# A change to a kernel

A Trainium2 kernel in raw Bass. Each change is traced through the code before it is run; then its result is given, and at the end why.

## The inputs

From the reference program:

~~~python
kernel_name = 'mk_flamingo_gated_d1_seqx_r8_6d6b5d'
~~~

The reference program's inputs, by name, type and shape:

~~~text
x: float32 [4, 256, 256]
ctx_1024: float32 [4, 256, 128]
g_xattn: float32 [1]
g_ffn: float32 [1]
L0_xattn_Wq: float32 [128, 128]
L0_xattn_bq: float32 [128]
L0_xattn_Wk: float32 [128, 128]
L0_xattn_bk: float32 [128]
L0_ffn_rw1: float32 [256, 128]
L0_ffn_rw2: float32 [128, 8]
L0_ffn_w1: float32 [8, 256, 1024]
L0_ffn_b1: float32 [8, 1024]
L0_ffn_w2: float32 [8, 1024, 256]
L0_ffn_b2: float32 [8, 256]
~~~

## The kernel

This version passes the check below. Parts that the changes do not touch are left out, as marked.

~~~python
import concourse.bass as bass
from concourse import mybir
from contextlib import ExitStack
P = 128
B, L, D = 4, 256, 256
C = 128
TOK = B * L
T = TOK // P
N_EXP, HID, TOPK = 8, 1024, 2
DC = D // P
HC = HID // P
RH = 128
EPS = 1e-5
BLOCKS = (TOPK * TOK + N_EXP + N_EXP * (P - 1)) // P
SLOTS = 1 << (BLOCKS * P - 1).bit_length()
ROWS_X = 1 + TOK + N_EXP
ZERO_TOKEN = 1 + TOK
SECOND = 2 * TOK
ROWS_Y = SECOND + TOK + 1
SKIP = 8 * TOK
QPE = 4
QUARTERS = QPE * N_EXP
QW = D * HID // P // 2
# ... lines 24 to 29 stand in the diff
C_LT = C_DESC + N_EXP
C_THR = C_LT + N_EXP * (N_EXP + 1)
C_BLK = C_THR + N_EXP
# ... lines 33 to 39 stand in the diff
    ACT = mybir.ActivationFunctionType
    X = mybir.AxisListType.X
    ctx = ExitStack()
    with ctx:
        def sb(name, shape, dt):
            return ctx.enter_context(nc.sbuf_tensor(name, shape, dt))
        def sem(name):
# ... lines 47 to 52 stand in the diff
        w1_hi, w1_lo = [w[:, :, :].rearrange("p (e q) n -> p e q n", q=QPE) for w in (w_hi, w_lo)]
        w2_hi, w2_lo = [w[:, :, :].rearrange("p (e j q) (c n) -> p e j (q c) n", j=2, q=2, n=D) for w in (w_hi, w_lo)]
        stage = sb("stage", [P, RING, QW], F32)
        w1_words = [w[:, :, :].bitcast(mybir.dt.int32).rearrange("p (e q) n -> p e (q n)", q=QPE) for w in (w_hi, w_lo)]
        FETCH_SLOT = QUARTERS % RING
# ... lines 58 to 64 stand in the diff
        cf = sb("cf", [P, T, C], F32)
        cfT = sb("cfT", [P, TOK], F32)
        qT = sb("qT", [P, TOK], F32)
        kT = sb("kT", [P, TOK], F32)
        prob = sb("prob", [P, 2, 2, L], F32)
# ... lines 70 to 75 left out
        lnx_flat = lnx[:, :, :].rearrange("p t n -> p (t n)")
# ... lines 77 to 83 left out
        prob_of = [prob[:, 0, :, :], prob[:, 1, :, :]] + [
            cf_flat[:, 2 * L * u:2 * L * u + 2 * L].rearrange("p (j n) -> p j n", j=2) for u in range(2)]
        b1r_s = sb("b1r_s", [HC * N_EXP, P], F32)
        b1r = b1r_s[:, :]
# ... lines 88 to 94 stand in the diff
        eps = sb("eps", [P, 1], F32)
        pull = sb("pull", [P, T], F32)
        bns = sb("bns", [P, T, 6], F32)
# ... lines 98 to 106 left out
        identb = sb("identb", [P, P], BF16)
        upper16 = sb("upper16", [P, P], F16)
        ones16 = sb("ones16", [P, P], F16)
        iota16 = sb("iota16", [P, P], F16)
# ... lines 111 to 136 left out
        gidx = sb("gidx", [P, BLOCKS], I32)
        yidx = sb("yidx", [P, BLOCKS], I32)
        yt2 = sb("yt2", [P, BLOCKS], F32)
        gcol = sb("gcol", [P, 4], I32)
        ycol = sb("ycol", [P, 2], I32)
        held = sb("held", [P, N_EXP + 4], F32)
        held_v = sb("held_v", [P, 1], F32)
        warm = sb("warm", [P, 3], F32)
        z = sb("z", [P, T], F32)
# ... lines 146 to 152 stand in the diff
        h_hi = cf[:, :, :].rearrange("p t n -> p (t n)").bitcast(F16).rearrange(
            "p (u c n) -> p u c n", u=2, c=HC)
# ... lines 155 to 160 stand in the diff
        scratch = bank[6]
        lg2, sc, dlg2 = [scratch[:, TE * n:TE * n + TE].rearrange("p (t e) -> p t e", t=T) for n in range(3)]
        at = 3 * TE
        pick = scratch[:, at:at + TOPK * T].rearrange("p (k t) -> p k t", k=TOPK)
        slot, r_i = [scratch[:, at + n * TOPK * T:at + (n + 1) * TOPK * T].bitcast(I32) for n in (1, 2)]
        r_f = scratch[:, at + 3 * TOPK * T:at + 4 * TOPK * T]
# ... lines 167 to 172 stand in the diff
        thr = cst[:, C_THR:C_THR + N_EXP]
        eend = cst[:, C_END:C_END + N_EXP]
# ... lines 175 to 180 stand in the diff
        in_router, in_bias = sem("in_router"), sem("in_bias")
        in_w = [sem(f"in_w{r}") for r in range(RING)]
        hi_ready, lo_pool, lo_dve = sem("hi_ready"), sem("lo_pool"), sem("lo_dve")
        v_step = sem("v_step")
        small_ready, zero_ready, zero_sent = sem("small_ready"), sem("zero_ready"), sem("zero_sent")
        filler_ready = sem("filler_ready")
        var_ready, std_ready = sem("var_ready"), sem("std_ready")
        tg_ready = sem("tg_ready")
        tr_w, tr_ctx = sem("tr_w"), sem("tr_ctx")
        wT_ready, ctxT_a, ctxT_v = sem("wT_ready"), sem("ctxT_a"), sem("ctxT_v")
        q_done, k_done, q_ready, k_ready = sem("q_done"), sem("k_done"), sem("q_ready"), sem("k_ready")
        rinv_ready = sem("rinv_ready")
        energy, max_ready, exp_ready, prob_ready = sem("energy"), sem("max_ready"), sem("exp_ready"), sem("prob_ready")
        tr_ln, tr_p, probT_ready = sem("tr_ln"), sem("tr_p"), sem("probT_ready")
        lnT_v, lnT_a = sem("lnT_v"), sem("lnT_a")
        mixed, x2_ready, xn_ready = sem("mixed"), sem("x2_ready"), sem("xn_ready")
        tr_xn, xnT_ready, xnT_v, rh_done, rh_ready, logits = sem("tr_xn"), sem("xnT_ready"), sem("xnT_v"), sem("rh_done"), sem("rh_ready"), sem("logits")
        high_ready, split_ready = sem("high_ready"), sem("split_ready")
        table_sent = [sem("table_sent0"), sem("table_sent1")]
        choice_ready, counted, onehot_ready, rest_ready, codes_done, index_ready, eb_ready = [
            sem(n) for n in ("choice_ready", "counted", "onehot_ready", "rest_ready", "codes_done", "index_ready",
                             "eb_ready")]
        yidx_ready = sem("yidx_ready")
        elg_ready, hh_ready, hi_pool = sem("elg_ready"), sem("hh_ready"), sem("hi_pool")
        w1_fetched = [sem("w1_fetched0"), sem("w1_fetched1")]
        gcol_ready, ycol_ready = sem("gcol_ready"), sem("ycol_ready")
        gathered = [sem(f"gathered{s}") for s in range(4)]
        used_ready = sem("used_ready")
# ... lines 209 to 216 stand in the diff
        def high_done(q):
            mine = [k for k in range(q + 1) if (k in POOL_HIGHS) == (q in POOL_HIGHS)]
            return (hi_pool if q in POOL_HIGHS else hi_ready), len(mine)
# ... lines 220 to 224 left out
        def wait_weights(engine, q):
            for dve in (False, True):
                mine = [k for k in range(q + 1) if by_dve(k) == dve]
                if mine:
                    engine.wait_ge(*low_done(mine[-1]))
        FIRST_DEV, SECOND_DEV = (1, 3), (2, 4, 5, 6)
        JN = BLOCKS // 2
        LEAST = (TOPK * TOK + N_EXP + P - 1) // P
        LEAST_LAST, LEAST_ODD = (LEAST - 1) // 2, LEAST // 2
        def count(engine, col, least, most):
            return engine.value_load(used_i[0:1, col:col + 1], min_val=0, max_val=most - least) + least
        def last_pair(engine):
            return count(engine, 0, LEAST_LAST, JN - 1)
        def odd_blocks(engine):
# ... lines 239 to 244 stand in the diff
            return isinstance(i, int) and i < NS
        def xg_slot(i, u):
            return i % 4 if static(i) else u
# ... lines 248 to 250 left out
        def scattered_by(i, u):
            if static(i):
                return scattered[Y_SLOT[i]], 16 * (i // 4 + 1)
            return scattered[u], 8 * (i - u) - 16
        def slot_free(engine, i, u):
            if not static(i):
                engine.wait_ge(scattered[u], 8 * (i - u) - 32)
            elif i >= 4:
                engine.wait_ge(scattered[Y_SLOT[i]], 16)
# ... lines 260 to 265 left out
        def _(sp):
            sp.dma_start(cst[:, :], consts).then_inc(in_cst, 16)
            sp.dma_start(cf[:, :, :], ctx_in.rearrange("b (p j) c -> p b j c", p=P)).then_inc(in_ctx, 16)
# ... lines 269 to 271 left out
            sp.dma_start(b1r, b1.rearrange("e (c p) -> (e c) p", p=P)).then_inc(in_bias, 16)
            sp.dma_start(rw1_s[:, :, :], rw1.rearrange("(d p) n -> p d n", p=P)).then_inc(in_router, 16)
            sp.dma_start(rw2_s[:, :], rw2).then_inc(in_router, 16)
            for q in range(QUARTERS):
                if q >= RING:
                    sp.wait_ge(*high_done(q - RING))
                    sp.wait_ge(*low_done(q - RING))
                if q == 16:
                    sp.wait_ge(gathered[0], 16)
                e, half = q // QPE, q % 2
                if q % QPE < 2:
                    src = w1[e, P * half:P * half + P, :]
                    dst = stage[:, q % RING, :]
                else:
                    src = w2[e, HID // 2 * half:HID // 2 * (half + 1), :].rearrange("(c p) n -> p c n", p=P)
# ... lines 287 to 293 stand in the diff
                    sp.wait_ge(h_done, 4 * j + 2 * u - 2)
                for h in range(2):
                    sp.dma_start(w1f[:, u, h, :].bitcast(I32).unsqueeze(1),
                                 w1_words[h][:, bass.ds(e, 1), 0:QW]).then_inc(w1_fetched[u], 16)
            sp.wait_ge(eb_ready, 1)
            wait_weights(sp, QUARTERS - 3)
            fetch_w1(JS, 0)
# ... lines 301 to 325 stand in the diff
        @block.gpsimd
        def _(pool):
            wait = pool.wait_ge
            def lows(a, b):
                for q in range(a, b):
                    if by_dve(q):
                        continue
                    wait(*high_done(q))
# ... lines 334 to 337 left out
            def own(a, b):
                for q in range(a, b):
                    wait(in_w[q % RING], 16 * (q // RING + 1))
                    nc.gpsimd.tensor_copy(w_hi[:, q, :], stage[:, q % RING, :]).then_inc(hi_pool, 1)
                    lows(q, q + 1)
            def token_low(b):
                wait(high_ready, b + 1)
                hi_p, lo_p = split[b][:, :, 0:D], split[b][:, :, D:2 * D].bitcast(BF16)
                nc.gpsimd.tensor_tensor(out=lo_p, in0=lnx[:, 2 * b:2 * b + 2, :], in1=hi_p,
                                        op=ALU.subtract).then_inc(split_ready, 1)
            def hold(n):
                nc.gpsimd.tensor_tensor(out=held[:, n:n + 1], in0=cst[:, 0:1], in1=cst[:, 0:1], op=ALU.add)
            def gather(i, u):
# ... lines 351 to 353 left out
                else:
                    nc.gpsimd.tensor_copy(gcol[:, s:s + 1], gidx[:, bass.ds(i, 1)]).then_inc(gcol_ready, 1)
                    wait(gcol_ready, i - NS + 1)
                    hold(NS + 2 + u)
                    rows = gcol[:, s:s + 1]
                nc.gpsimd.indirect_dma_start(
                    out=xg[:, s, :], out_offset=None, in_=x_table,
                    in_offset=bass.IndirectOffsetOnAxis(ap=rows, axis=0)).then_inc(gathered[s], 16)
            def refill(i, u, freed, landed):
                wait(tr_x, freed + 1)
                wait(gathered[xg_slot(i, u)], landed)
                gather(i, u)
            def put(i, u):
                slot_free(pool, i, u)
                if static(i):
                    rows = yidx[:, i:i + 1]
                else:
                    nc.gpsimd.tensor_copy(ycol[:, u:u + 1], yidx[:, bass.ds(i, 1)]).then_inc(ycol_ready, 1)
                    wait(ycol_ready, i - NS + 1)
                    rows = ycol[:, u:u + 1]
                wait(y_ready, i + 1)
                hold(i if static(i) else NS + u)
                nc.gpsimd.indirect_dma_start(
# ... lines 377 to 384 stand in the diff
            lows(8, 10)
            wait(index_ready, 1)
            wait(zero_sent, 32)
            for u in range(2):
                wait(table_sent[u], 32)
# ... lines 390 to 396 left out
            wait(yidx_ready, 1)
# ... lines 398 to 404 left out
            wait(index_ready, 2)
# ... lines 406 to 408 left out
            put(4, 0)
            put(5, 1)
            def pair(j):
                for u in range(2):
# ... lines 413 to 434 stand in the diff
                    nc.scalar.activation(w_hi[:, q, :], stage[:, q % RING, :], ACT.Copy).then_inc(hi_ready, 1)
            act.wait_ge(zero_ready, 1)
            act.dma_start(x_table[0:1, :], zrow[0:1, :]).then_inc(zero_sent, 16)
            act.dma_start(x_table[ZERO_TOKEN:ROWS_X, :], zrow).then_inc(zero_sent, 16)
            nc.scalar.activation(warm[:, 0:1], eps[:, :], ACT.Sqrt)
            act.wait_ge(tr_ctx, 2)
            nc.scalar.activation(cfT[:, 512:1024].rearrange("c (b p j) -> c b j p", b=2, j=2),
                                 bank[2][:, :].rearrange("c (b j p) -> c b j p", b=2, j=2), ACT.Copy).then_inc(ctxT_a, 1)
            def project(h):
                act.wait_ge(q_done, h + 1)
                nc.scalar.activation(qT[:, 512 * h:512 * h + 512], bank[3 + h][:, :], ACT.Identity,
                                     bias=bqk[:, 0:1]).then_inc(q_ready, 1)
                act.wait_ge(k_done, h + 1)
                nc.scalar.activation(kT[:, 512 * h:512 * h + 512], bank[5 + h][:, :], ACT.Identity,
                                     bias=bqk[:, 1:2]).then_inc(k_ready, 1)
# ... lines 450 to 455 left out
            def shares(b):
                act.wait_ge(rinv_ready, b + 1)
                for j in range(2):
                    last = nc.scalar.activation(diag[:, b, j, :], ident, ACT.Copy,
                                                scale=rinv[:, 2 * b + j:2 * b + j + 1])
# ... lines 461 to 547 left out
            def gelu_half(i, u, e, half):
# ... lines 549 to 554 left out
                last.then_inc(gelu_done, 1)
            def hidden_high(i, u, half):
                act.wait_ge(gelu_done, 2 * i + half + 1)
                if half == 0 and i > 1:
                    act.wait_ge(y_done, i - 1)
                nc.scalar.activation(h_hi[:, u, 4 * half:4 * half + 4, :],
                                     bank[(0 if u == 0 else 6) + half][:, :].rearrange("p (c n) -> p c n", n=P),
                                     ACT.Copy).then_inc(hh_ready, 1)
# ... lines 563 to 569 left out
            jl, used = last_pair(act), used_blocks(act)
            def gelus(i, u):
                e = act.value_load(eb[0:1, bass.ds(i, 1)], min_val=0, max_val=N_EXP - 1)
                for half in range(2):
                    gelu_half(i, u, e, half)
            with act.Fori(JS, JN - 1) as j:
                with act.If(j < jl):
# ... lines 577 to 584 stand in the diff
            def step(ins):
                steps[0] += 1
                ins.then_inc(v_step, 1)
                dve.wait_ge(v_step, steps[0])
            def low(q):
                dve.wait_ge(*high_done(q))
                nc.vector.tensor_tensor(out=w_lo[:, q, :], in0=stage[:, q % RING, :], in1=w_hi[:, q, :],
                                        op=ALU.subtract).then_inc(lo_dve, 1)
# ... lines 593 to 595 left out
            nc.vector.memset(cb[:, :], 1.0).then_inc(zero_ready, 1)
# ... lines 597 to 611 left out
            def maxima(b):
                dve.wait_ge(energy, b + 1)
                nc.vector.tensor_reduce(out=nmax[:, 2 * b:2 * b + 2],
                                        in_=bank[e_bank[b]][:, :].rearrange("p (j n) -> p j n", j=2),
                                        axis=X, op=ALU.max, negate=True).then_inc(max_ready, 1)
# ... lines 617 to 715 left out
            nc.vector.tensor_tensor(out=M16[:, T - 1:2 * T - 1, :], in0=E16[:, 0, :, :], in1=second,
                                    op=ALU.add).then_inc(choice_ready, 1)
# ... lines 718 to 727 left out
            with nc.allow_low_precision(reason="whole numbers below 2 ** 12, one of them above 0"):
                step(nc.vector.tensor_reduce(out=slot, in_=sprod.rearrange("p k t e -> p (k t) e"),
                                             axis=X, op=ALU.add))
            step(nc.vector.tensor_scalar(r_i, slot, P - 1, None, ALU.bitwise_and))
            step(nc.vector.tensor_copy(r_f, r_i))
# ... lines 733 to 739 stand in the diff
                                        in1=r_f[:, k:k + FOUR].unsqueeze(2).broadcast_to(kf),
                                        op=ALU.is_equal).then_inc(onehot_ready, 1)
            dve.wait_ge(codes_done, 1)
            first = bank[0][:, 0:N_EXP]
            step(nc.vector.tensor_copy(code[:, 0:N_EXP], first))
            nc.vector.scalar_tensor_tensor(out=gidx[:, 0:N_EXP], in0=code[:, 0:N_EXP], scalar=-1.0, in1=first,
                                           op0=ALU.mult, op1=ALU.max).then_inc(index_ready, 1)
# ... lines 747 to 757 left out
            def counts_of_choices():
                nc.vector.tensor_reduce(out=tot[:, :, :],
                                        in_=bank[5][:, 0:P].rearrange("p (k t e) -> p k e t", k=TOPK, t=T),
                                        axis=X, op=ALU.add).then_inc(yidx_ready, 1)
# ... lines 762 to 775 left out
            def rest_of_blocks(spare):
# ... lines 777 to 789 left out
                with nc.allow_low_precision(reason="whole numbers below 2 ** 12, one of them above 0"):
                    step(nc.vector.tensor_reduce(out=rslot, in_=rprod.rearrange("p k t e -> p (k t) e"),
                                                 axis=X, op=ALU.add))
# ... lines 793 to 809 left out
            def used_counts(spare):
# ... lines 811 to 813 left out
                used = ((0, P + LEAST_LAST * 2 * P, 2 * P), (1, LEAST_ODD * 2 * P, 2 * P), (2, LEAST * P, P))
# ... lines 815 to 844 left out
            def hidden_split(i, u, half):
                if half == 0:
                    dve.wait_ge(y_done, i - 1)
                dve.wait_ge(gelu_done, 2 * i + half + 1)
                nc.vector.tensor_copy(h_hi[:, u, 4 * half:4 * half + 4, :], hidden_of(u, half)).then_inc(hh_ready, 1)
                hidden_low(i, u, half)
            def y_copy(i, u):
                dve.wait_ge(y_done, i + 1)
                slot_free(dve, i, u)
                nc.vector.tensor_copy(ysb[:, y_slot(i, u), :], bank[4 + u][:, 0:D]).then_inc(y_ready, 1)
            wp2 = wprod.rearrange("p k t e -> p k (t e)")
            def weights_of_choices():
                dve.wait_ge(elg_ready, 1)
                step(nc.vector.tensor_reduce(out=z[:, :], in_=elg[:, :, :], axis=X, op=ALU.add))
                step(nc.vector.reciprocal(z[:, :], z[:, :]))
                step(nc.vector.tensor_tensor(out=wp2, in0=e2,
                                             in1=elg[:, :, :].rearrange("p t e -> p (t e)").unsqueeze(1).broadcast_to(kte),
                                             op=ALU.mult))
                step(nc.vector.tensor_reduce(out=wk[:, :, :], in_=wprod, axis=X, op=ALU.add))
                step(nc.vector.scalar_tensor_tensor(out=wk[:, :, :], in0=wk[:, :, :], scalar=tg[:, 1:2],
                                                    in1=z[:, :].unsqueeze(1).broadcast_to([P, TOPK, T]),
                                                    op0=ALU.mult, op1=ALU.mult))
            def constant_weights(k):
                if k == 0:
                    step(nc.vector.tensor_scalar(act_f[:, :, :], tot[:, :, :], 0.0, None, ALU.is_gt))
                step(nc.vector.tensor_tensor(out=dcat[:, k, :, :], in0=e_bc(act_f[:, k, :]), in1=E16[:, k, :, :],
                                             op=ALU.subtract))
                step(nc.vector.tensor_tensor(out=dcat[:, k, :, :], in0=dcat[:, k, :, :], in1=t_bc(wk[:, k, :]),
                                             op=ALU.mult))
                step(nc.vector.tensor_tensor(out=wprod[:, k, :, :], in0=e_bc(act_f[:, k, :]), in1=t_bc(wk[:, k, :]),
                                             op=ALU.mult))
            def constant_sum():
                nc.vector.tensor_tensor(out=cat[:, :, 0:N_EXP], in0=dcat[:, 0, :, :], in1=dcat[:, 1, :, :], op=ALU.add)
                nc.vector.scalar_tensor_tensor(out=cat[:, :, 2 * N_EXP:CAT], in0=mv[:, :, 0:1], scalar=-1.0,
# ... lines 879 to 884 stand in the diff
            nc.vector.tensor_copy(b1T[:, :], bank[7][:, 0:HC * N_EXP])
            low(10)
            low(11)
# ... lines 888 to 893 left out
            behind = {0: (17,), 2: (21,), 3: (24,), 5: (28, 29), 6: (31,)}
            for i in range(NS - 1):
# ... lines 896 to 906 left out
                elif i == 4:
                    experts_of_blocks(aside[u])
                    used_counts(aside[u])
                for q in behind.get(i, ()):
# ... lines 911 to 917 stand in the diff
                else:
                    hidden_split(i - 1, 1, 1)
# ... lines 920 to 968 stand in the diff
            e_bank = [1, 2, 0, 7]
            def keep_busy(n, b, data):
                for _ in range(n):
                    mm(bank[b][:, :], data[:, 0:P], data, start=True, stop=True)
# ... lines 973 to 984 left out
            def project(h):
# ... lines 986 to 990 left out
                mm(bank[3 + h][:, :], wqkT[:, 0, :], cfT[:, 512 * h:512 * h + 512], start=True, stop=True).then_inc(q_done, 1)
# ... lines 992 to 1164 left out
            for i in range(NS):
                u = i % 2
                wait_weights(pe, QPE * i + 1)
                for c in range(HC):
# ... lines 1169 to 1171 left out
                    if i:
# ... lines 1173 to 1179 left out
                        elif i == NS - 1 and c == 3:
                            pe.wait_ge(used_ready, 1)
                            jl = last_pair(pe)
                        elif i == NS - 1 and c == 5:
                            used = used_blocks(pe)
# ... lines 1185 to 1198 left out
            def pair(j):
                i = 2 * j
                eb_ = first_half(j)
                load_experts(j + 1)
                for c in range(HC):
                    up(i + 1, 1, None, c)
                    if c == 3:
                        tokens_tr(i + 2, 0)
                    down(i, 0, eb_, c)
            wait_weights(pe, QUARTERS - 1)
            with pe.Fori(JS, JN - 1) as j:
# ... lines 1210 to 1245 stand in the diff
    import numpy as np
    c = np.zeros((P, C_ALL), np.float32)
    p = np.arange(P)
# ... lines 1249 to 1258 left out
    c[:, C_BLK:C_BLK + BLOCKS] = P * np.arange(BLOCKS)
    t = np.arange(T)
    token = 1 + L * (t // 2)[None, :] + 2 * p[:, None] + (t % 2)[None, :]
# ... lines 1262 to 1267 stand in the diff
    import concourse.bacc as _bacc
    from concourse import mybir as _mybir
# ... lines 1270 to 1283 left out
~~~

## The check

Each version is built for the chip and then run in the instruction-level simulator with its race detector on. The run must end, and the outputs must be finite and agree with the reference within bounds. A version can fail by a data race, a semaphore race, a deadlock, NaN or inf, wrong values, a read of memory that it has not written, or a refusal by the build. The simulator fills memory that was never written with NaN and refuses most reads of bytes that still belong to an earlier tile. The race detector takes semaphore waits and drains, with what follows from them, as order. Queue order serves between TensorE's matmuls and transposes, except in the row-tile case below; on another engine it does not order a compute instruction's write after an earlier compute instruction's read, whatever the distance. It also counts as data races, when nothing orders them, two engines on one PSUM bank and 32-partition quadrant, reads included; two matmuls from different row tiles of one tiling mode into one bank and quadrant; and two Pool instructions in which different Q7 cores both read or both write the same 16 partitions, the cores being counted from each operand's start partition. A wait on an engine's compute instruction covers its earlier compute instructions. Most reads of SBUF or PSUM bytes last written under another tensor's name are refused, padding included.

## Change 1, to the kernel above

~~~diff
--- before.py
+++ after.py
@@ -24,6 +24,8 @@
 RING = 6
 PIECE = 256
 CAT = 2 * N_EXP + 1
+PARTS_A, PARTS_B = (0, 0, 0, 1, 1, 2), (0, 1, 2, 0, 1, 0)
+KCAT = len(PARTS_A) * CAT
 BIG = 1e30
 C_ID, C_UP, C_IOTA = 0, P, 2 * P
 C_DESC = 3 * P
@@ -33,7 +35,9 @@
 C_TOK = C_BLK + BLOCKS
 C_DUM = C_TOK + TOPK * T
 C_END = C_DUM + N_EXP
-C_ALL = C_END + N_EXP
+C_TILE = C_END + N_EXP
+C_PART = C_TILE + T
+C_ALL = C_PART + 3
 def flamingo_moe_kernel(nc, x, ctx_in, g_x, g_f, Wq, bq, Wk, bk, rw1, rw2, w1, b1, w2, b2, consts, out):
     F32, F16, BF16, I32 = mybir.dt.float32, mybir.dt.float16, mybir.dt.bfloat16, mybir.dt.int32
     ALU = mybir.AluOpType
@@ -47,6 +51,7 @@
             return ctx.enter_context(nc.semaphore(name))
         x_table = nc.dram_tensor("x_table", [ROWS_X, 2 * D], F16, kind="Internal").ap()
         y_table = nc.dram_tensor("y_table", [ROWS_Y, D], F32, kind="Internal").ap()
+        w_table = nc.dram_tensor("w_table", [ROWS_Y, 1], F32, kind="Internal").ap()
         w_hi = sb("w_hi", [P, QUARTERS, QW], F16)
         w_lo = sb("w_lo", [P, QUARTERS, QW], BF16)
         filler = w_hi[:, QUARTERS - 1, 0:512]
@@ -58,7 +63,8 @@
         w1f = stage[:, FETCH_SLOT:FETCH_SLOT + 4, :].rearrange("p (u h) n -> p u h n", u=2)
         w1f_hi = [w1f[:, u, 0, :].bitcast(F16).rearrange("p (d n) -> p d n", d=DC) for u in range(2)]
         w1f_lo = [w1f[:, u, 1, :].bitcast(BF16).rearrange("p (d n) -> p d n", d=DC) for u in range(2)]
-        y_in = stage[:, :, :].rearrange("p a (b n) -> p (a b) n", n=D)
+        y_in = stage[:, 0:2, :].rearrange("p a (b n) -> p (a b) n", n=D)
+        y_in2 = w_hi[:, 0:QPE, :].rearrange("p a n -> p (a n)").bitcast(F32).rearrange("p (t n) -> p t n", n=D)
         cst = sb("cst", [P, C_ALL], F32)
         xs = sb("xs", [P, T, D], F32)
         lnx = sb("lnx", [P, T, D], F32)
@@ -88,7 +94,7 @@
         rw1_s = sb("rw1_s", [P, DC, RH], F32)
         rw2_s = sb("rw2_s", [P, N_EXP], F32)
         b1T = sb("b1T", [P, HC * N_EXP], F32)
-        cb = sb("cb", [CAT, D], F32)
+        cb = sb("cb", [KCAT, D], F32)
         bqk = sb("bqk", [P, 2], F32)
         gate = sb("gate", [P, 2], F32)
         tg = sb("tg", [P, 2], F32)
@@ -146,7 +152,17 @@
         wk = sb("wk", [P, TOPK, T], F32)
         act_f = sb("act_f", [P, TOPK, N_EXP], F32)
         cat = sb("cat", [P, T, CAT], F32)
-        catT = kT[0:CAT, :]
+        catT = kT[:, 0:4 * P].bitcast(BF16)[0:KCAT, :]
+        cb_rest, cat_rest = qT[0:KCAT, 0:D], qT[:, 0:T * CAT].rearrange("p (t e) -> p t e", t=T)
+        cb_parts = [qT[0:KCAT, D + P * n:D + P * n + P].bitcast(BF16) for n in range(3)]
+        cb_wide = qT[0:KCAT, D + 3 * P:D + 5 * P].bitcast(BF16)
+        cb_split = cb_wide[:, 0:D]
+        cat_split = lnx_flat[:, 4 * D:4 * D + T * KCAT // 2].bitcast(BF16).rearrange("p (t e) -> p t e", t=T)
+        zeros = lnx_flat[:, 7 * D:8 * D]
+        owner = prob[:, :, :, :].rearrange("p a b n -> p (a b n)").bitcast(F16).rearrange("p (u t n) -> p u t n", u=2, t=T)
+        last_token = sb("last_token", [P, 2], F32)
+        last_row = sb("last_row", [P, 2], I32)
+        w_slot = sb("w_slot", [P, 2], F32)
         xg = probT[:, :, :, :].rearrange("p a b n -> p (a b n)").bitcast(F16).rearrange(
             "p (u n) -> p u n", u=4)
         xT = cfT[:, 0:2 * D].bitcast(F16).rearrange("p (u n) -> p u n", u=2)
@@ -155,6 +171,8 @@
         h_lo = lnT[:, :, :, :].rearrange("p a b n -> p (a b n)").bitcast(BF16).rearrange(
             "p (u c n) -> p u c n", u=2, c=HC)
         ysb = lnx_flat[:, 0:4 * D].rearrange("p (u n) -> p u n", u=4)
+        yw_hi = [ysb[:, 2 + u, 0:P].bitcast(F16) for u in range(2)]
+        yw_lo = [ysb[:, 2 + u, P:D].bitcast(BF16) for u in range(2)]
         bank = [ctx.enter_context(nc.psum_tensor(f"bank{i}", [P, 512], F32)) for i in range(8)]
         tokens_p = bank[1][:, L:L + T]
         dlg = bank[3][:, 0:TE].rearrange("p (t e) -> p t e", t=T)
@@ -167,6 +185,7 @@
         second = scratch[:, 4 * TE:5 * TE].rearrange("p (t e) -> p t e", t=T)
         sprod = scratch[:, 6 * TE:8 * TE].rearrange("p (k t e) -> p k t e", k=TOPK, t=T)
         aside = [bank[2 + u][:, 2 * P:4 * P] for u in range(2)]
+        tile_of = [aside[1 - u][:, 0:T] for u in range(2)]
         ident = cst[:, C_ID:C_ID + P]
         desc = cst[:, C_DESC:C_DESC + N_EXP]
         lt = cst[:, C_LT:C_LT + N_EXP * (N_EXP + 1)].rearrange("p (a b) -> p a b", a=N_EXP)
@@ -175,6 +194,8 @@
         iota_b = cst[:, C_BLK:C_BLK + BLOCKS]
         tokp1 = cst[:, C_TOK:C_TOK + TOPK * T].rearrange("p (k t) -> p k t", k=TOPK)
         dcode = cst[:, C_DUM:C_DUM + N_EXP]
+        tile_base = cst[:, C_TILE:C_TILE + T]
+        in_part = [cst[0:KCAT, C_PART + n:C_PART + n + 1] for n in range(3)]
         in_cst, in_ctx, in_wqk, in_bqk, in_gate = [
             sem(n) for n in ("in_cst", "in_ctx", "in_wqk", "in_bqk", "in_gate")]
         in_x = [sem("in_x0"), sem("in_x1")]
@@ -209,8 +230,14 @@
         scattered = [sem(f"scattered{s}") for s in range(4)]
         tr_x, xT_ready, h_done, gelu_done, h_ready, y_done, y_ready = [
             sem(n) for n in ("tr_x", "xT_ready", "h_done", "gelu_done", "h_ready", "y_done", "y_ready")]
-        tr_cat, catT_ready, cat_ready, in_cb, const_done, out_ready, out_sent = [
-            sem(n) for n in ("tr_cat", "catT_ready", "cat_ready", "in_cb", "const_done", "out_ready", "out_sent")]
+        tr_cat, catT_ready, cat_ready, cat_split_ready, cb_ready, in_cb, out_ready, out_sent = [
+            sem(n) for n in ("tr_cat", "catT_ready", "cat_ready", "cat_split_ready", "cb_ready", "in_cb", "out_ready",
+                             "out_sent")]
+        weights_sent, row_ready, zeros_ready, zeros_sent, in_w_slot, owner_ready = [
+            sem(n) for n in ("weights_sent", "row_ready", "zeros_ready", "zeros_sent", "in_w_slot", "owner_ready")]
+        high_y, low_y = [[sem(f"{n}_y{u}") for u in range(2)] for n in ("high", "low")]
+        first_scaled, first_added, both_added, all_added = [
+            sem(n) for n in ("first_scaled", "first_added", "both_added", "all_added")]
         in_y = [[sem(f"in_y{k}_{q}") for q in range(T // 2)] for k in range(TOPK)]
         DVE_QUARTERS = (6, 7, 10, 11, 12, 13, 15, 17, 18, 19, 21, 22, 24, 25, 26, 28, 29, 30, 31)
         POOL_HIGHS = (0, 1, 2, 3, 4, 5)
@@ -239,6 +266,8 @@
             return count(engine, 1, LEAST_ODD, JN)
         def used_blocks(engine):
             return count(engine, 2, LEAST, BLOCKS)
+        OUT_BANK = (2, 3, 6, 7)
+        FOUR = 4
         NS = N_EXP
         JS = NS // 2
         def static(i):
@@ -287,7 +316,8 @@
                     dst = stage[:, q % RING, :].rearrange("p (c n) -> p c n", n=D)
                 sp.dma_start(dst, src).then_inc(in_w[q % RING], 16)
             sp.wait_ge(zero_ready, 2)
-            sp.dma_start(cb[N_EXP:2 * N_EXP, :], b2).then_inc(in_cb, 16)
+            for g in range(len(PARTS_B)):
+                sp.dma_start(cb[CAT * g + N_EXP:CAT * g + 2 * N_EXP, :], b2).then_inc(in_cb, 16)
             def fetch_w1(j, u):
                 e = sp.value_load(eb[0:1, bass.ds(2 * j + u, 1)], min_val=0, max_val=N_EXP - 1)
                 if not isinstance(j, int) or j > JS:
@@ -301,25 +331,30 @@
             fetch_w1(JS, 1)
             sp.wait_ge(used_ready, 1)
             jl, odd = last_pair(sp), odd_blocks(sp)
-            with sp.Fori(JS + 1, JN - 1) as j:
+            for j in (JS + 1, JS + 2):
+                for u in range(2):
+                    fetch_w1(j, u)
+            for i in range(JS, NS):
+                sp.wait_ge(*scattered_by(i, i % 2))
+            for g in range(len(PARTS_B)):
+                sp.dma_start(cb[CAT * g:CAT * g + N_EXP, :],
+                             y_table[ZERO_TOKEN:ZERO_TOKEN + N_EXP, :]).then_inc(in_cb, 16)
+            with sp.Fori(JS + 3, JN - 1) as j:
                 with sp.If(j < jl):
                     for u in range(2):
                         fetch_w1(j, u)
             for u in range(2):
                 fetch_w1(jl, u)
-            for i in range(JS, NS):
-                sp.wait_ge(*scattered_by(i, i % 2))
-            sp.dma_start(cb[0:N_EXP, :], y_table[ZERO_TOKEN:ZERO_TOKEN + N_EXP, :]).then_inc(in_cb, 16)
-            sp.wait_ge(scattered[0], 16 * jl - 16)
-            sp.wait_ge(scattered[1], 16 * odd - 32)
+            wait_weights(sp, QUARTERS - 1)
+            sp.wait_ge(zeros_sent, 32)
+            sp.wait_ge(scattered[0], 16 * jl - 32)
+            sp.wait_ge(scattered[1], 16 * odd - 48)
+            for k, q in ((0, 0), (0, 1), (1, 0), (0, 2), (1, 1), (0, 3), (1, 2), (1, 3)):
+                r0 = 1 + k * SECOND + 2 * q * P
+                sp.dma_start((y_in, y_in2)[k][:, 2 * q:2 * q + 2, :],
+                             y_table[r0:r0 + 2 * P, :].rearrange("(p t) n -> p t n", p=P)).then_inc(in_y[k][q], 16)
             for q in range(T // 2):
-                for k in range(TOPK):
-                    r0 = 1 + k * SECOND + 2 * q * P
-                    sp.dma_start(y_in[:, k * T + 2 * q:k * T + 2 * q + 2, :],
-                                 y_table[r0:r0 + 2 * P, :].rearrange("(p t) n -> p t n", p=P)
-                                 ).then_inc(in_y[k][q], 16)
-            for q in range(T // 2):
-                sp.wait_ge(out_ready, 2 * q + 2)
+                sp.wait_ge(out_ready, q + 1)
                 sp.dma_start(out.rearrange("b (p j) n -> p b j n", p=P)[:, q, :, :],
                              y_in[:, 2 * q:2 * q + 2, :]).then_inc(out_sent, 16)
             sp.wait_ge(out_sent, 16 * (T // 2))
@@ -377,8 +412,8 @@
                     out=y_table, out_offset=bass.IndirectOffsetOnAxis(ap=rows, axis=0),
                     in_=ysb[:, y_slot(i, u), :], in_offset=None, bounds_check=ROWS_Y - 1,
                     oob_is_err=False).then_inc(scattered[y_slot(i, u)], 16)
-            nc.gpsimd.dma_start(gate[:, 0:1], g_x.rearrange("(o a) -> o a", a=1).broadcast_to([P, 1])).then_inc(in_gate, 16)
-            nc.gpsimd.dma_start(gate[:, 1:2], g_f.rearrange("(o a) -> o a", a=1).broadcast_to([P, 1])).then_inc(in_gate, 16)
+            nc.gpsimd.dma_start(bqk[:, 0:1], bq.rearrange("(p a) -> p a", a=1)).then_inc(in_bqk, 16)
+            nc.gpsimd.dma_start(bqk[:, 1:2], bk.rearrange("(p a) -> p a", a=1)).then_inc(in_bqk, 16)
             own(0, 6)
             for b in range(4):
                 token_low(b)
@@ -413,22 +448,51 @@
                     refill(2 * j + 2 + u, u, 2 * j + u, 16 * (j - 1))
                     put(2 * j - 2 + u, u)
             pool.wait_ge(used_ready, 1)
-            jl, used = last_pair(pool), used_blocks(pool)
+            jl, odd, used = last_pair(pool), odd_blocks(pool), used_blocks(pool)
             pair(JS)
-            with pool.Fori(JS + 1, JN - 1) as j:
+            nc.gpsimd.memset(zeros, 0.0).then_inc(zeros_ready, 1)
+            nc.gpsimd.memset(w_slot[:, :], 0.0).then_inc(zeros_ready, 1)
+            for u, b in ((0, 2 * jl), (1, 2 * odd - 1)):
+                nc.gpsimd.tensor_copy(last_row[:, u:u + 1], yidx[:, bass.ds(b, 1)]).then_inc(row_ready, 1)
+            pair(JS + 1)
+            wait(zeros_ready, 2)
+            nc.gpsimd.dma_start(w_table[0:1, :], zeros[0:1, 0:1]).then_inc(weights_sent, 16)
+            nc.gpsimd.dma_start(w_table[1 + TOK:1 + SECOND, :].rearrange("(p j) o -> p (j o)", p=P),
+                                zeros[:, 0:TOK // P]).then_inc(weights_sent, 16)
+            wait(cat_ready, 1)
+            for k in range(TOPK):
+                nc.gpsimd.dma_start(w_table[1 + k * SECOND:1 + k * SECOND + TOK, :].rearrange(
+                    "(b p j) o -> p b (j o)", b=B, j=2), wk[:, k, :].rearrange("p (b j) -> p b j", b=B)).then_inc(
+                        weights_sent, 16)
+            pair(JS + 2)
+            wait(weights_sent, 64)
+            wait(row_ready, 2)
+            for u in range(2):
+                nc.gpsimd.indirect_dma_start(
+                    out=w_slot[:, u:u + 1], out_offset=None, in_=w_table,
+                    in_offset=bass.IndirectOffsetOnAxis(ap=last_row[:, u:u + 1], axis=0), bounds_check=ROWS_Y - 1,
+                    oob_is_err=False).then_inc(in_w_slot, 16)
+            pair(JS + 3)
+            for u in range(2):
+                nc.gpsimd.indirect_dma_start(
+                    out=y_table, out_offset=bass.IndirectOffsetOnAxis(ap=last_row[:, u:u + 1], axis=0),
+                    in_=zeros, in_offset=None, bounds_check=ROWS_Y - 1, oob_is_err=False).then_inc(zeros_sent, 16)
+            with pool.Fori(JS + 4, JN - 1) as j:
                 with pool.If(j < jl):
                     pair(j)
-            for u in range(2):
-                put(2 * jl - 2 + u, u)
-            put(2 * jl, 0)
+            put(2 * jl - 2, 0)
             with pool.If(2 * jl + 1 < used):
-                put(2 * jl + 1, 1)
+                put(2 * jl - 1, 1)
+            for q in range(T // 2):
+                wait(first_scaled, q + 1)
+                nc.gpsimd.tensor_tensor(out=y_in[:, 2 * q:2 * q + 2, :], in0=y_in[:, 2 * q:2 * q + 2, :],
+                                        in1=xs[:, 2 * q:2 * q + 2, :], op=ALU.add).then_inc(first_added, 1)
         @block.scalar
         def _(act):
             act.dma_start(wqk[:, 0, :], Wq).then_inc(in_wqk, 16)
             act.dma_start(wqk[:, 1, :], Wk).then_inc(in_wqk, 16)
-            act.dma_start(bqk[:, 0:1], bq.rearrange("(p a) -> p a", a=1)).then_inc(in_bqk, 16)
-            act.dma_start(bqk[:, 1:2], bk.rearrange("(p a) -> p a", a=1)).then_inc(in_bqk, 16)
+            act.dma_start(gate[:, 0:1], g_x.rearrange("(o a) -> o a", a=1).broadcast_to([P, 1])).then_inc(in_gate, 16)
+            act.dma_start(gate[:, 1:2], g_f.rearrange("(o a) -> o a", a=1).broadcast_to([P, 1])).then_inc(in_gate, 16)
             def high(a, b):
                 for q in range(a, b):
                     act.wait_ge(in_w[q % RING], 16 * (q // RING + 1))
@@ -577,8 +641,36 @@
                     for u in range(2):
                         gelus(2 * j + u, u)
             gelus(2 * jl, 0)
+            def catT_copies():
+                act.wait_ge(tr_cat, 1)
+                for h in range(2):
+                    nc.scalar.activation(catT[:, 4 * P * h:4 * P * (h + 1)], aside[h].bitcast(BF16)[0:KCAT, :],
+                                         ACT.Copy).then_inc(catT_ready, 1)
+            def high_of_y(i, u):
+                act.wait_ge(y_done, i + 1)
+                act.wait_ge(in_w_slot, 32)
+                act.wait_ge(scattered[2 + u], 32)
+                nc.scalar.activation(yw_hi[u], bank[4 + u][:, 0:D], ACT.Copy, scale=w_slot[:, u:u + 1]).then_inc(high_y[u], 1)
+            def scale_first(q):
+                act.wait_ge(in_y[0][q], 16)
+                for t in (2 * q, 2 * q + 1):
+                    last = nc.scalar.activation(y_in[:, t, :], y_in[:, t, :], ACT.Copy, scale=wk[:, 0, t:t + 1])
+                last.then_inc(first_scaled, 1)
             with act.If(2 * jl + 1 < used):
                 gelus(2 * jl + 1, 1)
+                catT_copies()
+                high_of_y(2 * jl, 0)
+                scale_first(0)
+                high_of_y(2 * jl + 1, 1)
+                scale_first(1)
+            with act.Else():
+                catT_copies()
+                high_of_y(2 * jl - 1, 1)
+                scale_first(0)
+                scale_first(1)
+                high_of_y(2 * jl, 0)
+            for q in range(2, T // 2):
+                scale_first(q)
         @block.vector
         def _(dve):
             steps = [0]
@@ -733,7 +825,6 @@
             nc.vector.scalar_tensor_tensor(out=oh_first.rearrange("p k t e -> p k (t e)"), in0=rank2, scalar=float(P),
                                            in1=Etok[:, :, :, :].rearrange("p k t e -> p k (t e)"),
                                            op0=ALU.is_lt, op1=ALU.mult)
-            FOUR = 4
             kf = [P, FOUR, P]
             for k in range(0, TOPK * T, FOUR):
                 nc.vector.tensor_tensor(out=ohr[:, k:k + FOUR, :], in0=iota16[:, :].unsqueeze(1).broadcast_to(kf),
@@ -879,6 +970,36 @@
                                                in1=pull[:, :].unsqueeze(2), op0=ALU.mult, op1=ALU.mult)
                 nc.vector.tensor_tensor(out=cat[:, :, N_EXP:2 * N_EXP], in0=wprod[:, 0, :, :], in1=wprod[:, 1, :, :],
                                         op=ALU.add).then_inc(cat_ready, 1)
+            def cat_parts():
+                dve.wait_ge(cat_ready, 1)
+                part = [cat_split[:, :, CAT * g:CAT * (g + 1)] for g in range(len(PARTS_A))]
+                step(nc.vector.tensor_copy(part[0], cat[:, :, :]))
+                step(nc.vector.tensor_tensor(out=cat_rest, in0=cat[:, :, :], in1=part[0], op=ALU.subtract))
+                step(nc.vector.tensor_copy(part[3], cat_rest))
+                nc.vector.tensor_tensor(out=part[5], in0=cat_rest, in1=part[3], op=ALU.subtract).then_inc(cat_split_ready, 1)
+                nc.vector.tensor_copy(part[1], part[0]).then_inc(cat_split_ready, 1)
+                nc.vector.tensor_copy(part[2], part[0]).then_inc(cat_split_ready, 1)
+                nc.vector.tensor_copy(part[4], part[3]).then_inc(cat_split_ready, 1)
+            def constant_parts():
+                dve.wait_ge(in_cb, 16 * 2 * len(PARTS_B))
+                step(nc.vector.tensor_copy(cb_parts[0], cb[:, :]))
+                step(nc.vector.tensor_tensor(out=cb_rest, in0=cb[:, :], in1=cb_parts[0], op=ALU.subtract))
+                step(nc.vector.tensor_copy(cb_parts[1], cb_rest))
+                step(nc.vector.tensor_tensor(out=cb_parts[2], in0=cb_rest, in1=cb_parts[1], op=ALU.subtract))
+            def constant_choice():
+                nc.vector.memset(cb_wide[:, D:2 * D], 0.0).then_inc(cb_ready, 1)
+                step(nc.vector.tensor_scalar(cb_split, cb_parts[0], in_part[0], None, ALU.mult))
+                step(nc.vector.scalar_tensor_tensor(out=cb_split, in0=cb_parts[1], scalar=in_part[1], in1=cb_split,
+                                                    op0=ALU.mult, op1=ALU.add))
+                nc.vector.scalar_tensor_tensor(out=cb_split, in0=cb_parts[2], scalar=in_part[2], in1=cb_split,
+                                               op0=ALU.mult, op1=ALU.add).then_inc(cb_ready, 1)
+            def owners(u, b):
+                step(nc.vector.tensor_copy(last_token[:, u:u + 1], gidx[:, bass.ds(b, 1)]))
+                step(nc.vector.tensor_scalar(tile_of[u], tile_base, last_token[:, u:u + 1], 0.5, ALU.add, ALU.mult))
+                for t in range(0, T, FOUR):
+                    nc.vector.tensor_tensor(out=owner[:, u, t:t + FOUR, :], in0=iota16[:, :].unsqueeze(1).broadcast_to(kf),
+                                            in1=tile_of[u][:, t:t + FOUR].unsqueeze(2).broadcast_to(kf),
+                                            op=ALU.is_equal).then_inc(owner_ready, 1)
             scatter_rows(0, N_EXP, first, scratch[:, 0:N_EXP])
             counts_of_choices()
             dve.wait_ge(tr_w, 2)
@@ -911,7 +1032,7 @@
                     low(q)
                 hidden_low(i + 1, 1 - u, 0)
                 y_copy(i, u)
-            def pair(j):
+            def pair(j, between=(), behind=()):
                 i = 2 * j
                 if isinstance(j, int) and j == JS:
                     hidden_low(i - 1, 1, 1)
@@ -920,49 +1041,59 @@
                 xT_copy(i + 1, 1)
                 hidden_split(i, 0, 0)
                 y_copy(i - 1, 1)
+                for work in between:
+                    work()
                 hidden_split(i, 0, 1)
                 xT_copy(i + 2, 0)
                 hidden_split(i + 1, 1, 0)
                 y_copy(i, 0)
-            pair(JS)
-            weights_of_choices()
-            constant_weights(0)
-            pair(JS + 1)
-            constant_weights(1)
-            constant_sum()
+                for work in behind:
+                    work()
+            pair(JS, behind=(weights_of_choices,))
             dve.wait_ge(used_ready, 1)
-            jl, used = last_pair(dve), used_blocks(dve)
-            with dve.Fori(JS + 2, JN - 1) as j:
+            jl, odd, used = last_pair(dve), odd_blocks(dve), used_blocks(dve)
+            pair(JS + 1, (lambda: constant_weights(0), lambda: constant_weights(1)), (constant_sum, cat_parts))
+            pair(JS + 2, (lambda: owners(0, 2 * jl),), (lambda: owners(1, 2 * odd - 1),))
+            pair(JS + 3, (constant_parts,), (constant_choice,))
+            with dve.Fori(JS + 4, JN - 1) as j:
                 with dve.If(j < jl):
                     pair(j)
+            def low_of_y(u):
+                dve.wait_ge(high_y[u], 1)
+                nc.vector.scalar_tensor_tensor(out=yw_lo[u], in0=bank[4 + u][:, 0:D], scalar=w_slot[:, u:u + 1], in1=yw_hi[u],
+                                               op0=ALU.mult, op1=ALU.subtract).then_inc(low_y[u], 1)
+            def add_second(q):
+                dve.wait_ge(first_added, q + 1)
+                dve.wait_ge(in_y[1][q], 16)
+                for t in (2 * q, 2 * q + 1):
+                    last = nc.vector.scalar_tensor_tensor(out=y_in[:, t, :], in0=y_in2[:, t, :], scalar=wk[:, 1, t:t + 1],
+                                                          in1=y_in[:, t, :], op0=ALU.mult, op1=ALU.add)
+                last.then_inc(both_added, 1)
             hidden_split(2 * jl - 1, 1, 1)
             xT_copy(2 * jl + 1, 1)
             hidden_split(2 * jl, 0, 0)
-            y_copy(2 * jl - 1, 1)
-            hidden_split(2 * jl, 0, 1)
             with dve.If(2 * jl + 1 < used):
+                y_copy(2 * jl - 1, 1)
+                hidden_split(2 * jl, 0, 1)
                 hidden_split(2 * jl + 1, 1, 0)
-            y_copy(2 * jl, 0)
-            with dve.If(2 * jl + 1 < used):
+                low_of_y(0)
                 hidden_split(2 * jl + 1, 1, 1)
-                y_copy(2 * jl + 1, 1)
-            dve.wait_ge(tr_cat, 1)
-            for half in range(2):
-                nc.vector.tensor_copy(catT[:, 512 * half:512 * half + 512],
-                                      bank[half][0:CAT, :]).then_inc(catT_ready, 1)
+                add_second(0)
+                low_of_y(1)
+                add_second(1)
+            with dve.Else():
+                hidden_split(2 * jl, 0, 1)
+                low_of_y(1)
+                add_second(0)
+                add_second(1)
+                low_of_y(0)
+            for q in range(2, T // 2):
+                add_second(q)
             for q in range(T // 2):
-                dve.wait_ge(in_y[0][q], 16)
-                dve.wait_ge(const_done, q + 1)
-                for t in (2 * q, 2 * q + 1):
-                    last = nc.vector.scalar_tensor_tensor(
-                        out=y_in[:, t, :], in0=y_in[:, t, :], scalar=wk[:, 0, t:t + 1],
-                        in1=bank[(2, 3, 6, 7)[q]][:, (t % 2) * D:(t % 2 + 1) * D], op0=ALU.mult, op1=ALU.add)
-                step(last)
-                dve.wait_ge(in_y[1][q], 16)
-                for t in (2 * q, 2 * q + 1):
-                    nc.vector.scalar_tensor_tensor(
-                        out=y_in[:, t, :], in0=y_in[:, T + t, :], scalar=wk[:, 1, t:t + 1],
-                        in1=y_in[:, t, :], op0=ALU.mult, op1=ALU.add).then_inc(out_ready, 1)
+                dve.wait_ge(both_added, q + 1)
+                dve.wait_ge(all_added, q + 1)
+                nc.vector.tensor_tensor(out=y_in[:, 2 * q:2 * q + 2, :], in0=bank[OUT_BANK[q]][:, :].rearrange(
+                    "p (t n) -> p t n", t=2), in1=y_in[:, 2 * q:2 * q + 2, :], op=ALU.add).then_inc(out_ready, 1)
         @block.tensor
         def _(pe):
             mm, tr = nc.tensor.matmul, nc.tensor.transpose
@@ -1210,36 +1341,51 @@
                 with pe.If(j < jl):
                     pair(j)
             eb_ = first_half(jl)
-            def residual_to(q):
-                mm(bank[(2, 3, 6, 7)[q]][:, :], ident, xs[:, 2 * q:2 * q + 2, :].rearrange("p t n -> p (t n)"),
-                   start=True, stop=False)
+            pe.wait_ge(cat_split_ready, 4)
+            pe.wait_ge(xT_ready, 2 * jl + 2)
+            for t in range(T):
+                last = tr(aside[t // 4].bitcast(BF16)[0:KCAT, P * (t % 4):P * (t % 4) + P], cat_split[:, t, :], identb[:, :])
+            last.then_inc(tr_cat, 1)
+            def constants_of(q):
+                t = 2 * q
+                mm(bank[OUT_BANK[q]][:, :], catT[:, P * t:P * t + P], cb_wide, start=True, stop=False)
+                mm(bank[OUT_BANK[q]][:, D:2 * D], catT[:, P * t + P:P * t + 2 * P], cb_split, start=False, stop=False)
+            def owned_by(u, final):
+                pe.wait_ge(high_y[u], 1)
+                pe.wait_ge(low_y[u], 1)
+                for t in range(T):
+                    o = bank[OUT_BANK[t // 2]][:, (t % 2) * D:(t % 2 + 1) * D]
+                    mm(o, owner[:, u, t, :], yw_hi[u], start=False, stop=False)
+                    last = mm(o, owner[:, u, t, :], yw_lo[u], start=False, stop=(final and t % 2 == 1))
+                    if final and t % 2:
+                        last.then_inc(all_added, 1)
+            def first_constants():
+                pe.wait_ge(cb_ready, 2)
+                pe.wait_ge(catT_ready, 2)
+                constants_of(0)
+                constants_of(1)
             with pe.If(2 * jl + 1 < used):
                 for c in range(HC):
                     up(2 * jl + 1, 1, None, c)
                     down(2 * jl, 0, eb_, c)
                 el = pe.value_load(eb[0:1, bass.ds(2 * jl + 1, 1)], min_val=0, max_val=N_EXP - 1)
-                residual_to(0)
+                first_constants()
                 for c in range(HC):
                     down(2 * jl + 1, 1, el, c)
+                constants_of(2)
+                constants_of(3)
+                pe.wait_ge(owner_ready, 2 * T // FOUR)
+                owned_by(0, False)
+                owned_by(1, True)
             with pe.Else():
-                residual_to(0)
+                first_constants()
                 for c in range(HC):
                     down(2 * jl, 0, eb_, c)
-            pe.wait_ge(gelu_done, 2 * used)
-            pe.wait_ge(xT_ready, 2 * jl + 2)
-            pe.wait_ge(cat_ready, 1)
-            for t in range(T):
-                last = tr(bank[t // 4][0:CAT, P * (t % 4):P * (t % 4) + P], cat[:, t, :], ident)
-            last.then_inc(tr_cat, 1)
-            for q in range(1, T // 2):
-                residual_to(q)
-            pe.wait_ge(catT_ready, 2)
-            pe.wait_ge(in_cb, 32)
-            for t in range(T):
-                last = mm(bank[(2, 3, 6, 7)[t // 2]][:, (t % 2) * D:(t % 2 + 1) * D], catT[:, P * t:P * t + P],
-                          cb[:, :], start=False, stop=(t % 2 == 1))
-                if t % 2:
-                    last.then_inc(const_done, 1)
+                constants_of(2)
+                constants_of(3)
+                pe.wait_ge(owner_ready, 2 * T // FOUR)
+                owned_by(1, False)
+                owned_by(0, True)
 _INS = ['x', 'ctx_1024', 'g_xattn', 'g_ffn', 'L0_xattn_Wq', 'L0_xattn_bq', 'L0_xattn_Wk', 'L0_xattn_bk',
         'L0_ffn_rw1', 'L0_ffn_rw2', 'L0_ffn_w1', 'L0_ffn_b1', 'L0_ffn_w2', 'L0_ffn_b2']
 def shape_constants():
@@ -1262,6 +1408,9 @@
     c[:, C_TOK:C_TOK + TOPK * T] = np.concatenate([token, -token], axis=1)
     c[e, C_DUM + e] = ZERO_TOKEN + e
     c[:, C_END:C_END + N_EXP] = P
+    c[:, C_TILE:C_TILE + T] = -(1 + L * (t // 2) + t % 2)[None, :]
+    for g, part in enumerate(PARTS_B):
+        c[CAT * g:CAT * (g + 1), C_PART + part] = 1
     return c
 def kernel(**inputs):
     import numpy as _np
~~~

### Trace

1. Inventory, in diff order.
- Constants: PARTS_A/B, KCAT = 6*17 = 102, C_TILE, C_PART. `w_table` [3073,1] is new.
- `y_in` shrinks to stage slots 0-1. `y_in2` is w_hi quarters 0-3. `cb` becomes 102 rows.
- `catT` becomes bf16 in kT. The `cb_*`/`cat_rest` views lie in qT, `cat_split`/`zeros` in lnx, `owner` in prob, `yw_hi/lo` in ysb slots 2-3, `tile_of` in banks 3 and 2.
- New semaphores. SP: six b2 loads, six y_table loads, y loads split by k. Pool: gate/bqk swapped, weight table, zero scatter, x added.
- ACT: catT copies, scaled y, first scaling. DVE: splits, owners, final adds. PE: bf16 constants, owner matmuls in banks 2, 3, 6, 7.

2. Numbers. BLOCKS = 3072/128 = 24, JN = 12, LEAST = 17, LEAST_LAST = LEAST_ODD = 8. So used is 17..24, jl = (used-1)//2 is 8..11 and odd = used//2 is 8..12. Straight-line pairs 4, 5, 6, 7 always precede jl ≥ 8, and the loops start at 8. SP fetches 5, 6, then 7.. in the loop, then jl: each pair once.

3. Sizes. QW = 1024. `y_in` has 2*1024 = 8*256 words. `y_in2` has 4*1024 F16 = 2048 F32. In qT, cb_rest is 0:256, the parts 256:640, cb_wide 640:896, inside 1024. cat_split takes lnx words 1024:1432, zeros 1792:2048, ysb 0:1024: disjoint. owner is 2*8*128 = 2048 F16, exactly prob. The new SBUF tensors are a few words each.

4. Constant split. Groups pair (A0,B0),(A0,B1),(A0,B2),(A1,B0),(A1,B1),(A2,B0). `part[1]`, `part[2]` copy A0 and `part[4]` copies A1, matching PARTS_A. C_PART has one 1 per row at PARTS_B[g], so `cb_split` picks one part exactly. Each in-place step is waited through v_step. Row 16 of each group keeps the memset 1.0. Does reuse of qT by cb_rest race the read of cat_rest? `constant_parts` opens with a `step` on a later DVE instruction, whose wait covers the earlier read.

5. in_cb: 6 b2 loads give 96, 6 y_table loads make 192; the wait is 16*2*6 = 192. The y_table rows belong to static blocks, and SP waits `scattered_by(4..7)` = 32 on all four slots. A third scatter on a slot requires 32 to have been seen, so partial counts cannot satisfy the wait. DVE needs this in pair 7; the puts of 6 and 7 occur in Pool's pair 4, so no cycle forms.

6. w_table rows: 0; 1025..2048 as zeros (128*8); 1..1024 and 2049..3072 from wk. All 3073 rows are written and `weights_sent` reaches 64. The `"(b p j) o"` order matches token = 1+256b+2p+j. Invalid rows are skipped, leaving the memset 0 in w_slot, and that memset is waited on through `zeros_ready` 2. Pool's `wait(cat_ready, 1)` sits after pair 5. DVE's pair 5 needs gathers 12 and 13 and puts 8 and 9, all issued in Pool's pair 5 before that wait.

7. Last blocks. Even used: blocks 2jl and 2jl+1 = 2*odd-1 are not put; puts end at 2jl-1. Odd used: 2jl-1 = 2*odd-1 and 2jl are omitted; puts end at 2jl-2. SP waits 16*jl-32, which is block 2jl-2 (8*(2jl-2)-16), and 16*odd-48, which is block 2*odd-3. The zero scatter fills the omitted rows, and `sp.wait_ge(zeros_sent, 32)` orders it before the y loads.

8. Owners. tile_base + token gives ((token-1-256b-j)/2) = p on a match. Row 0 gives at most -0.5. Dummies ≥ 1025 give 127.5 or ≥ 128 even for t = 6, 7. No false match. iota16 is F16 with exact small integers. Increments: 2 per call, 4 in all, and the PE wait is 2*8//4 = 4.

9. Do the `tile_of` accesses collide with PE token transposes? owners(0) uses bank 3 after `xT_copy(i+1, 1)`. PE's next bank-3 transpose follows `down(i, 0, ...)`, which depends on hidden_split(i,0,1), queued behind owners on DVE with v_step waits. owners(1) uses bank 2 after `xT_copy(i+2, 0)`; the next bank-2 transpose is at c == 3 of the next `pair`, after `first_half`, whose work on block i+1 depends on `hidden_split(i - 1, 1, 1)` of DVE's next pair. The inner waits of `first_half` are left out; the data flow needs them.

10. Tail banks. PE waits `xT_ready, 2 * jl + 2` and `cat_split_ready, 4`, then transposes bf16 into the upper halves of banks 2 and 3: 4*128 bf16 = 256 words each. Input and output types agree. ACT copies both; PE waits `catT_ready, 2` before `start=True` on these banks. Banks 6 and 7 are overwritten after the downs of the last odd block, hence after its h_low reads. `constants_of` starts the whole 512-column bank with the zero-padded cb_wide, so all later start=False matmuls add. The removed gelu_done wait guarded banks 0/1, no longer overwritten here.

11. y banks. high_of_y reads bank 4+u after y_done, and DVE's low_of_y waits high_y, so two readers do not meet. Slots 2 and 3 of ysb are free by `scattered[2 + u], 32`. The low part has one PSUM input, which is legal. Even-branch order: DVE's low_of_y(0) needs down(2jl) and not the last down, then hidden_split(2jl+1,1,1) frees the last down; ACT scales quarter 0 before high_of_y(2jl+1), and of the puts SP's loads need those through 2jl-1. Odd branch: high_of_y(2jl-1) needs y_done 2jl, given by first_half(jl). No cycle.

12. Output chain: ACT scale, `first_scaled`, Pool add of xs, `first_added`, DVE add, `both_added`, then `all_added` on PE for each bank, `out_ready` q+1. Every in-place rewrite is waited on.

13. Does y_in2 overwrite expert 0's weights in use? All blocks up to used-3 are scattered, so only the last two matter. Expert 0 can hold at most 1025 slots, 9 blocks, 8 of them extra (8..15 in ascending order). With 9 blocks for it, the others need at least 9, so used ≥ 18 and the last two start at 16. The order of the extra blocks and eb of an unused odd block are in left-out lines. stage slots 2-5 hold w1f, disjoint from y_in, and `wait_weights(sp, QUARTERS - 1)` closes the staging reads.

14. Other aliases of lnx, qT and prob stand in left-out lines, and so does the home of dcat and wprod. Pool's early `memset(zeros, ...)` after pair 4 is exposed to them. Nothing printed shows an unordered overlap.

15. Weighing: no printed line yields a fault. The riskiest access is the DMA into y_in2 over expert 0's quarters, closed by the two `scattered` waits plus the block count. A data race through an unseen alias is the main remaining risk. The forecast is a pass.

Verdict before the run: it passes the check (chance of passing: 72 in 100).

### Result

The version passed the check. It also gave the right result on a Trainium2 chip.

## Why change 1 passed

A near version deadlocked:

~~~text
DeadlockException: Deadlock detected!
simulate(): machine quiescent with 37 timeline(s) still parked — deadlock:
  core 0 I-2407: parked on SemWait { wait: SyncWait { sync_type: semaphore, id: 118, ant_name: Some("v_step"), wait_mode: sem_ge_imm, wait_value: Some(86), wait_reg: None }, receive_overhead_ns: 11 }
  core 0 I-4367: parked on SemWait { wait: SyncWait { sync_type: semaphore, id: 205, ant_name: Some("low_y0"), wait_mode: sem_ge_imm, wait_value: Some(1), wait_reg: None }, receive_overhead_ns: 29 }
~~~

From that version to this one (the hunks that bear on the fault; 4 others are left out):

~~~diff
--- before.py
+++ after.py
@@ -236,5 +237,6 @@
             sem(n) for n in ("weights_sent", "row_ready", "zeros_ready", "zeros_sent", "in_w_slot", "owner_ready")]
         high_y, low_y = [[sem(f"{n}_y{u}") for u in range(2)] for n in ("high", "low")]
-        first_scaled, first_added, all_added = sem("first_scaled"), sem("first_added"), sem("all_added")
+        first_scaled, first_added, both_added, all_added = [
+            sem(n) for n in ("first_scaled", "first_added", "both_added", "all_added")]
         in_y = [[sem(f"in_y{k}_{q}") for q in range(T // 2)] for k in range(TOPK)]
         DVE_QUARTERS = (6, 7, 10, 11, 12, 13, 15, 17, 18, 19, 21, 22, 24, 25, 26, 28, 29, 30, 31)
@@ -1066,5 +1069,5 @@
                     last = nc.vector.scalar_tensor_tensor(out=y_in[:, t, :], in0=y_in2[:, t, :], scalar=wk[:, 1, t:t + 1],
                                                           in1=y_in[:, t, :], op0=ALU.mult, op1=ALU.add)
-                step(last)
+                last.then_inc(both_added, 1)
             hidden_split(2 * jl - 1, 1, 1)
             xT_copy(2 * jl + 1, 1)
@@ -1088,4 +1091,5 @@
                 add_second(q)
             for q in range(T // 2):
+                dve.wait_ge(both_added, q + 1)
                 dve.wait_ge(all_added, q + 1)
                 nc.vector.tensor_tensor(out=y_in[:, 2 * q:2 * q + 2, :], in0=bank[OUT_BANK[q]][:, :].rearrange(
~~~

The easiest place to break was the tail, where DVE code sits in both `dve.If(2 * jl + 1 < used)` and its `dve.Else()`. The helper `step` counts in Python: `steps[0] += 1`, then `dve.wait_ge(v_step, steps[0])`. Both bodies are traced, but only one runs.

The near version ended `add_second` with `step(last)`. The If body's two calls raise the traced count by 2. On the Else path those increments never execute, yet the first `add_second(0)` there waits for a value 2 too high. DVE stops before `low_of_y(0)`. PE's Else body reaches `owned_by(0, True)`, which waits for `low_y[0]`. That fits the message: one wait on `v_step` 86, one on `low_y0` 1. The ids are not mapped to lines, so the pairing is likely. In the If body `low_of_y(0)` precedes `add_second(0)`, so the message points to Else.

Here `last.then_inc(both_added, 1)` stands outside the count. Either path plus the shared calls yields 4, and `dve.wait_ge(both_added, q + 1)` keeps the order before the in-place final add. The kernel before the change had its `step(last)` in an unconditional loop, where traced and executed counts agreed. The rule follows from the code; the message confirms the hang. The other hunks are not shown to matter here.

The trace in hindsight. The forecast was right, but no step tested the deciding point. Step 11 said "No cycle" from data flow alone, and step 12 named `both_added` without asking why `step` was unusable inside branches.

Step 2, "the loops start at 8": true for Pool and DVE; SP's starts at `JS + 3` = 7, ACT's and PE's at `JS` = 4.

Step 6, "needs gathers 12 and 13 and puts 8 and 9": the printed DVE lines of pair 5 reach `xT_copy(12, 0)` and a slot wait of 48, so gather 12 and put 8; block 13 is copied in pair 6.

Step 9, "with v_step waits": the last `tile_of` reads raise only `owner_ready`.

Steps 5, 9, 13 and 14 rested partly on left-out lines; the pass settles their doubts for the tested inputs only.

To carry over. When an instruction whose semaphore target is counted while the code is traced moves into an If/Else, compare traced with executed increments on each path; a separate semaphore with equal increments on both paths, waited for at a value that is not counted while the code is traced (here `q + 1`), avoids the mismatch.
